# A change to a kernel

A Trainium2 kernel in raw Bass. Each change is traced through the code before it is run; then its result is given, and at the end why.

## The inputs

From the reference program:

~~~python
kernel_name = 'mk_gnn_ffn_d2_gnn_r32_cc86c4'
~~~

The reference program's inputs, by name, type and shape:

~~~text
x: float32 [256, 512]
src: int32 [4352]
dst: int32 [4352]
edge_attr_512: float32 [4352, 512]
L0_gnn_W: float32 [512, 512]
L0_gnn_b: float32 [512]
L0_gnn_diffusion_weights: float32 [4]
L0_ffn_Wr: float32 [512, 4]
L0_ffn_br: float32 [4]
L0_ffn_Wgate: float32 [4, 512, 4]
L0_ffn_bgate: float32 [4, 4]
L0_ffn_W1: float32 [16, 512, 64]
L0_ffn_W3: float32 [16, 512, 64]
L0_ffn_W2: float32 [16, 64, 512]
L1_gnn_path_coeffs: float32 [64]
L1_gnn_path_indices: int32 [64, 3]
L1_ffn_controller: float32 [512, 16, 4]
L1_ffn_f1: float32 [512, 16, 4, 32]
L1_ffn_f2: float32 [16, 4, 32, 512]
~~~

## The kernel

This version passes the check below. Parts that the changes do not touch are left out, as marked.

~~~python
import concourse.bass as bass
from concourse import mybir
from contextlib import ExitStack
def graph_and_experts(nc, x, src, dst, edge, gnn_w, gnn_b, diff_w, wr, br, wgate, bgate,
                      w1, w3, w2, coef, paths, ctrl, f1, f2, out):
    F32, BF16, I32 = mybir.dt.float32, mybir.dt.bfloat16, mybir.dt.int32
    ALU, ACT, AX = mybir.AluOpType, mybir.ActivationFunctionType, mybir.AxisListType
    P = 128
    N, D = x.shape
    H = N // P
    KC = D // P
    E = src.shape[0]
    T = E // P
    NP = coef.shape[0]
    U = 32
    NS = D // U
    G = wr.shape[1]
    EX = wgate.shape[1]
    HC = w2.shape[0] // P
    STEPS = diff_w.shape[0] - 1
    TG = 16
    NG = N // TG
    ES = ctrl.shape[1]
    FC = f2.shape[0] // P
    EQ = ES // FC
    FE = P // EQ
    PH = P // TG
    BLOCKS = [10, 14, 10]
    FIRST = [0, 10, 24]
    KEPT = [5, 5, 4]
    PT = 4
    SB = (NS * U).bit_length() - 1
    PG = 16
    NB = len(BLOCKS)
    QT = -(-T // 4)
    BMAX = max(BLOCKS)
    LATE = FIRST[2]
    SLOTS = 7
    DR = 2
    SPLIT = 5
    assert sum(BLOCKS) == T and STEPS == 3
    with ExitStack() as ctx:
        def sb(name, shape, dt=F32):
            return ctx.enter_context(nc.sbuf_tensor(name, shape, dt))
        def sem(name):
            return ctx.enter_context(nc.semaphore(name))
        psum = ctx.enter_context(nc.psum_tensor("psum", [P, 8 * 512], F32))
        bank = [psum[:, i * 512:(i + 1) * 512] for i in range(8)]
        def path_sums(k):
            return psum[:, bass.ds(k * PT + 4 * 512, PT * U)]
        xs = sb("xs", [P, H, D])
        xn = sb("xn", [P, H, D])
        edges = sb("edges", [P, T, D])
        src_t = sb("src_t", [P, H, T * P], BF16)
        big = sb("big", [P, KC * D + 2 * KC * w1.shape[1] + HC * D + T * N + 2 * T + 3 * NP])
        prod = sb("prod", [P, SLOTS, BMAX, U])
        dst_oh = sb("dst_oh", [P, DR, N])
        xparts = sb("xparts", [P, 3, H, D], BF16)
        ident = sb("ident", [P, P])
        iota_b = sb("iota_b", [P, N], BF16)
        node_id = sb("node_id", [P, H])
        zero_b = sb("zero_b", [P, P], BF16)
        coef_b = sb("coef_b", [P, NP])
        path_w = sb("path_w", [1, NP], I32)
        idx_f = sb("idx_f", [P, 2, T])
        stats = sb("stats", [P, H, 6])
        mv = sb("mv", [P, H, 2])
        rstd = sb("rstd", [P, H])
        root = sb("root", [P, H + 1])
        eps = sb("eps", [P, 1])
        small = prod[:].rearrange("p s t u -> p (s t u)")
        def carve(base, dt_size=4):
            at = [0]
            flat = base
            def take(shape, dt=F32):
                n = 1
                for s in shape:
                    n *= s
                words = n if dt != BF16 else (n + 1) // 2
                v = flat[:, at[0]:at[0] + words]
                at[0] += words
                assert at[0] <= flat.shape[1], (at[0], flat.shape)
                if dt != F32:
                    v = v.bitcast(dt)
                names = "abcd"[:len(shape)]
                if len(shape) > 1:
                    v = v.rearrange(f"p ({' '.join(names)}) -> p {' '.join(names)}",
                                    **{c: s for c, s in zip(names, shape)})
                return v
            return take
        take = carve(big[:, :])
        w_sb = take([KC, D])
        w1_sb = take([KC, w1.shape[1]])
        w3_sb = take([KC, w3.shape[1]])
        w2_sb = take([HC, D])
        src_oh = take([T, N], BF16)
        dst_ohb = take([T, N], BF16)
        idx_i = take([2, T], I32)
        path_i = take([NP, 3], I32)[0:1]
        take = carve(big[:, :])
        x1g = [take([BLOCKS[0], D]), take([BLOCKS[1], D])]
        sum_room = [take([BLOCKS[0], D]), take([BLOCKS[1] - KEPT[1], D])]
        kept_sums = [sum_room[0][:, 0:KEPT[0], :], x1g[1][:, 0:KEPT[1], :], sum_room[0][:, 0:KEPT[2], :]]
        rest_sums = [sum_room[0][:, KEPT[0]:, :], sum_room[1], sum_room[0][:, KEPT[2]:, :]]
        take = carve(x1g[1][:, KEPT[1]:, :].rearrange("p t f -> p (t f)"))
        sum_parts = take([SPLIT, 3, D], BF16)
        dst_split = take([SPLIT, N], BF16)
        late = edges[:, LATE:T, :].rearrange("p t f -> p (t f)")
        take = carve(late)
        xnT = take([KC, N])
        bias_b = take([D])
        eye = take([H, N])
        adj = take([H, N])
        cur = take([H, D])
        cmat = take([H, N])
        link_b = take([H, N], BF16)
        rsum = take([H, 1])
        rinv = take([H, 1])
        w0sum = take([H, 1])
        series, series2 = (xparts[:, k].rearrange("p h d -> p (h d)").bitcast(F32).rearrange("p (h n) -> p h n", h=H)
                           for k in range(2))
        src_bc = carve(small)([T * P], BF16)
        take = carve(late)
        take([KC, N])
        hT = take([HC, N])
        gate = [take([N]), take([N])]
        twT = take([N])
        spread = take([HC * P])
        src_b = take([T], BF16)
        ident_b = take([P], BF16)
        dw_b = take([STEPS + 1])
        route_bias = take([G + EX])
        tw_sb = take([H * EX])
        w_cat = take([KC, G + EX])
        take = carve(edges[:, 0:LATE, :].rearrange("p t f -> p (t f)"))
        f1_sb = take([KC, f1.shape[1]])
        f2_lo = take([6, D])
        ctrl_sb = take([KC, ES])
        f2_hi = carve(late)([FC - 6, D])
        take = carve(big[:, :])
        xnT2 = take([KC, N])
        logit = take([N])
        tie = take([N])
        top = take([NG])
        permT = take([N])
        permT_b = take([N], BF16)
        select = take([FC * P], BF16)
        group_of = take([PH])
        perm_bd = take([H, PH, ES])
        yT = take([KC, ES, NG])
        perm_f = take([FC, N])
        inner = take([FC, NG])
        z = take([FC, N])
        def load_words(engine, words, n):
            regs = [engine.alloc_register(f"{engine.engine.name}_word{i}") for i in range(n, n + PG)]
            engine.load(regs, path_w[0:1, n % NP:n % NP + PG])
            for i, r in enumerate(regs):
                words[n + i] = engine.snap(r, donate=True, min_val=0, max_val=2 ** (3 * SB) - 1)
        def column(words, n, k):
            v = words[n]
            if k:
                v = v // 2 ** (SB * k)
            if k < 2:
                v = v % 2 ** SB
            return nc.s_assert_within(v, 0, (NS - 1) * U,
                                      skip_runtime_bounds_check_because="segment numbers are below the segments")
        def scatter_order(b):
            tiles = [FIRST[b] + i % BLOCKS[b] for i in range(KEPT[b], KEPT[b] + BLOCKS[b])]
            return [(FIRST[b] + i, t) for i, t in enumerate(tiles)]
        def tile_sums(b, t):
            i = t - FIRST[b]
            return kept_sums[b][:, i, :] if i < KEPT[b] else rest_sums[b][:, i - KEPT[b], :]
        def scatter_paths(b):
            n = BLOCKS[b - 1] if b else 0
            return [1 + i * (NP - 4) // n for i in range(n)]
        def gather_paths(b):
            n = BLOCKS[b + 1] if b + 1 < NB else 0
            return [3 + i * (NP - 4) // n for i in range(n)]
        scatter_tile = {n: t for b in range(NB) for n, t in scatter_order(b)}
        split_tiles = [t for _, t in scatter_order(NB - 1)][BLOCKS[NB - 1] - SPLIT:]
        def gather_bank(t):
            return bank[(0, 1, 2, 4, 5, 6, 7, 3)[t % 8]] if t < BLOCKS[0] else bank[0]
        def copied_before(t):
            return (min(t, BLOCKS[0]) + 1) // 2 + max(t - BLOCKS[0], 0)
        def sum_banks(b):
            return [4, 5, 6, 7] + [1] * (KEPT[b] - PT)
        def banks_before(b):
            return sum(len(sum_banks(i)) for i in range(b))
        def perm_bank(j):
            return bank[6 + j % 2] if j < 4 else bank[j - 4]
        def f2_sb(c):
            return f2_lo[:, c, :] if c < 6 else f2_hi[:, c - 6, :]
        x_in, idx_in, w_in, w1_in, w3_in, w2_in = (sem(n) for n in
                                                   ("x_in", "idx_in", "w_in", "w1_in", "w3_in", "w2_in"))
        edge_in = [sem(f"edge_in{b}") for b in range(NB)]
        ctrl_in, f1_in, f2_in, f2b_in, small_in, stored = (sem(n) for n in ("ctrl_in", "f1_in", "f2_in", "f2b_in", "small_in", "stored"))
        bias_in, path_in, packed = sem("bias_in"), sem("path_in"), sem("packed")
        made = sem("made")
        const = sem("const")
        chain = sem("chain")
# ... lines 201 to 205 left out
        cnt_ps, link_ready, sym_ps, adj_ready = (sem(n) for n in ("cnt_ps", "link_ready", "sym_ps", "adj_ready"))
        cmat_ready, s2_ps, s3_ps, series_ready, series2_ready = (
            sem(n) for n in ("cmat_ready", "s2_ps", "s3_ps", "series_ready", "series2_ready"))
        diff_ps, relu_done = sem("diff_ps"), sem("relu_done")
        logit_ps, route_in, exp_done, tw_ready, twT_ps, twT_ready = (
            sem(n) for n in ("logit_ps", "route_in", "exp_done", "tw_ready", "twT_ps", "twT_ready"))
        up_ps, gated, hid, tw_ps, hid_w, down_ps, x2_ready = (
            sem(n) for n in ("up_ps", "gated", "hid", "tw_ps", "hid_w", "down_ps", "x2_ready"))
        part_a, part_r = sem("part_a"), sem("part_r")
        gat_ps, gathered, gathered_odd = sem("gat_ps"), sem("gathered"), sem("gathered_odd")
# ... lines 216 to 223 left out
        pf_ps, pf_ready, in_ps, in_low, in_high, z_ready, res_ps, fin = (
            sem(n) for n in ("pf_ps", "pf_ready", "in_ps", "in_low", "in_high", "z_ready", "res_ps", "fin"))
        sel_ready = sem("sel_ready")
        neg_ready, dist_made = sem("neg_ready"), sem("dist_made")
        block = ctx.enter_context(nc.Block())
        def halves(ap):
            return ap.rearrange("(h p) f -> p h f", p=P)
        def rows(ap):
            return ap.rearrange("(c p) n -> p c n", p=P)
        edge_v = edge.rearrange("(p t) f -> p t f", p=P)
        @block.sync
        def _(sp):
            sp.dma_start(idx_i[:, 0], src.rearrange("(p t) -> p t", p=P)).then_inc(idx_in, 16)
            sp.dma_start(idx_i[:, 1], dst.rearrange("(p t) -> p t", p=P)).then_inc(idx_in, 16)
            sp.dma_start(xs[:], halves(x)).then_inc(x_in, 16)
            sp.dma_start(bias_b, gnn_b.rearrange("(o n) -> o n", o=1).broadcast_to([P, D])).then_inc(bias_in, 16)
            sp.dma_start(dw_b, diff_w.rearrange("(o n) -> o n", o=1).broadcast_to([P, STEPS + 1])).then_inc(bias_in, 16)
            sp.dma_start(w_sb, rows(gnn_w)).then_inc(w_in, 16)
            sp.dma_start(w1_sb, rows(w1)).then_inc(w1_in, 16)
            sp.dma_start(w3_sb, rows(w3)).then_inc(w3_in, 16)
            sp.dma_start(w2_sb, rows(w2)).then_inc(w2_in, 16)
            for b in range(NB - 1):
                t = FIRST[b]
                sp.dma_start(edges[:, t:t + BLOCKS[b], :], edge_v[:, t:t + BLOCKS[b], :]).then_inc(edge_in[b], 16)
            sp.wait_ge(x2_ready, H)
            sp.dma_start(edges[:, LATE:T, :], edge_v[:, LATE:T, :]).then_inc(edge_in[NB - 1], 16)
            sp.wait_ge(mults, NP * (NB - 1))
            sp.dma_start(ctrl_sb, rows(ctrl)).then_inc(ctrl_in, 16)
            sp.dma_start(f1_sb, rows(f1)).then_inc(f1_in, 16)
            sp.dma_start(f2_lo, rows(f2)[:, 0:6, :]).then_inc(f2_in, 16)
            sp.wait_ge(mults, NP * NB)
            sp.dma_start(f2_hi, rows(f2)[:, 6:FC, :]).then_inc(f2b_in, 16)
            for h in range(H):
                sp.wait_ge(fin, h + 1)
                sp.dma_start(halves(out)[:, h, :], xs[:, h, :]).then_inc(stored, 16)
            sp.wait_ge(stored, 16 * H)
        @block.gpsimd
        def _(pool):
            def eye_of(ap, base, made_at):
                pool.wait_ge(made, made_at)
                return nc.gpsimd.affine_select(out=ap, in_=ap, compare_op=ALU.not_equal, fill=1.0, base=base,
                                               pattern=[[-1, ap.shape[-1]]], channel_multiplier=1)
            nc.gpsimd.memset(ident[:], 0.0).then_inc(made, 1)
            nc.gpsimd.memset(ident_b, 0.0).then_inc(made, 1)
            nc.gpsimd.memset(eye, 0.0).then_inc(made, 1)
            nc.gpsimd.memset(zero_b[:], 0.0).then_inc(const, 1)
            nc.gpsimd.iota(iota_b[:], pattern=[[1, N]], base=0, channel_multiplier=0,
                           allow_small_or_imprecise_dtypes=True).then_inc(const, 1)
            nc.gpsimd.iota(node_id[:], pattern=[[P, H]], base=0, channel_multiplier=1,
                           allow_small_or_imprecise_dtypes=True).then_inc(const, 1)
            nc.gpsimd.memset(eps[:], 1e-5).then_inc(const, 1)
            eye_of(ident[:], 0, 1).then_inc(const, 1)
            eye_of(ident_b, 0, 2).then_inc(const, 1)
            for h in range(H):
                eye_of(eye[:, h, :], P * h, 3).then_inc(const, 1)
            pool.wait_ge(xn_ready, 2 * H)
            nc.gpsimd.memset(spread[0:EX, :], 0.0).then_inc(made, 1)
            pool.wait_ge(made, 4)
            sp_v = spread[0:EX, :].rearrange("k (e j) -> k e j", e=EX)
            nc.gpsimd.affine_select(out=sp_v, in_=sp_v, compare_op=ALU.not_equal, fill=1.0, base=0,
                                    pattern=[[-1, EX], [0, HC * P // EX]], channel_multiplier=1).then_inc(sel_ready, 1)
            def clear(b):
                if b == 0:
                    pool.wait_ge(x2_ready, H)
                if b >= 2:
                    pool.wait_ge(scattered, FIRST[b - 1])
                nc.gpsimd.memset(rest_sums[b], 0.0).then_inc(cleared, 1)
            clear(0)
            clear(1)
            for b in range(NB):
                if b + 2 < NB:
                    clear(b + 2)
            pool.wait_ge(x3_ready, H)
            nc.gpsimd.memset(select[0:ES, :], 0.0).then_inc(made, 1)
            nc.gpsimd.memset(group_of, 1.0).then_inc(made, 1)
            nc.gpsimd.iota(tie[0:ES, :].rearrange("p (g t) -> p g t", t=TG), pattern=[[0, NG], [1, TG]], base=0,
                           channel_multiplier=0, allow_small_or_imprecise_dtypes=True).then_inc(sel_ready, 1)
            pool.wait_ge(made, 6)
            nc.gpsimd.affine_select(out=group_of, in_=group_of, compare_op=ALU.is_ge, fill=0.0, base=0,
                                    pattern=[[-TG, PH]], channel_multiplier=1).then_inc(made, 1)
            pool.wait_ge(made, 7)
            nc.gpsimd.affine_select(out=group_of, in_=group_of, compare_op=ALU.is_ge, fill=0.0, base=TG - 1,
                                    pattern=[[TG, PH]], channel_multiplier=-1).then_inc(sel_ready, 1)
            se_v = select[0:ES, :].rearrange("k (e j) -> k e j", e=ES)
            nc.gpsimd.affine_select(out=se_v, in_=se_v, compare_op=ALU.not_equal, fill=1.0, base=0,
                                    pattern=[[-1, ES], [0, FE]], channel_multiplier=1).then_inc(sel_ready, 1)
        @block.scalar
        def _(act):
            act.dma_start(route_bias[:, 0:G], br.rearrange("(o n) -> o n", o=1).broadcast_to([P, G])).then_inc(small_in, 16)
            act.dma_start(route_bias[:, G:], bgate.rearrange("(o n) -> o n", o=1).broadcast_to([P, EX])).then_inc(small_in, 16)
            act.dma_start(w_cat[:, :, 0:G], rows(wr)).then_inc(small_in, 16)
            act.dma_start(w_cat[:, :, G:], rows(wgate)).then_inc(small_in, 16)
            act.dma_start(coef_b[:], coef.rearrange("(o n) -> o n", o=1).broadcast_to([P, NP])).then_inc(small_in, 16)
            act.dma_start(path_i, paths.rearrange("(o n) k -> o n k", o=1)).then_inc(path_in, 16)
            def root_of_variance(n, h):
                act.wait_ge(var_ready, H * n + h + 1)
                nc.scalar.activation(root[:, h:h + 1], mv[:, h, 1:2], ACT.Sqrt, bias=eps[:]).then_inc(root_ready, 1)
            def copy_xnT(stage, to):
                act.wait_ge(xnT_ps, 2 * stage + 1)
                nc.scalar.activation(to[:, 0:2, :].rearrange("p c n -> p (c n)"), bank[0], ACT.Copy)\
                    .then_inc(xnT_ready, 1)
            act.wait_ge(const, 4)
            def copy_broadcast(lo, hi):
                for q in range(lo, hi):
                    n = min(4, T - 4 * q) * P
                    act.wait_ge(bc_ps, q + 1)
                    nc.scalar.activation(src_bc[:, q * 512:q * 512 + n], bank[6 + q % 2][:, 0:n], ACT.Copy)\
                        .then_inc(bc_copied, 1)
            nc.scalar.activation(root[:, H:H + 1], eps[:], ACT.Sqrt)
            copy_broadcast(0, 3)
            for h in range(H):
                root_of_variance(0, h)
            copy_broadcast(3, QT)
            copy_xnT(0, xnT)
            act.wait_ge(xnT_ps, 2)
            nc.scalar.activation(xnT[:, 2:4, :].rearrange("p c n -> p (c n)"), bank[1], ACT.Copy).then_inc(xnT_ready, 1)
            act.wait_ge(xnT_ready, 2)
            for h in range(H):
                act.wait_ge(diff_ps, h + 1)
                nc.scalar.activation(xn[:, h, :], bank[6 + h], ACT.Relu, scale=rinv[:, h, :]).then_inc(relu_done, 1)
            for h in range(H):
                root_of_variance(1, h)
            copy_xnT(1, xnT)
            act.wait_ge(route_in, 1)
            nc.scalar.activation(small[:, 0:40], small[:, 0:40], ACT.Exp).then_inc(exp_done, 1)
            for c in range(HC):
                act.wait_ge(up_ps, c + 1)
                if c >= 2:
                    act.wait_ge(hid, c - 1)
# ... lines 353 to 360 left out
            def copy_gathered(t):
                b = 0 if t < FIRST[1] else 1 if t < FIRST[2] else 2
                act.wait_ge(gat_ps, t + 1)
                if b >= 2 and t == FIRST[b]:
                    act.wait_ge(mults, NP * (b - 1))
                nc.scalar.activation(x1g[b % 2][:, t - FIRST[b], :], gather_bank(t), ACT.Copy).then_inc(gathered, 1)
            dists = [0]
            def make_one_hot(to, t, done):
                nc.scalar.activation(to, iota_b[:], ACT.Abs, bias=idx_f[:, 0, t:t + 1]).then_inc(dist_made, 1)
                dists[0] += 1
                act.wait_ge(dist_made, dists[0])
                nc.scalar.activation(to, to, ACT.Relu, scale=-1.0, bias=1.0).then_inc(done, 1)
            def one_hot(n):
                if n >= DR:
                    act.wait_ge(scattered, n - DR + 1)
                make_one_hot(dst_oh[:, n % DR, :], scatter_tile[n], dst_made)
# ... lines 377 to 381 left out
            for b in range(NB):
# ... lines 383 to 393 left out
                for i, q in enumerate(sum_banks(b)):
                    act.wait_ge(block_ps, banks_before(b) + i + 1)
                    if i < PT:
                        nc.scalar.activation(
                            kept_sums[b][:, 0:PT, i * P:(i + 1) * P].rearrange("p t (k u) -> p k t u", u=U),
                            bank[q].rearrange("p (k t u) -> p k t u", t=PT, u=U), ACT.Copy).then_inc(block_out, 1)
                    else:
                        nc.scalar.activation(kept_sums[b][:, i, :], bank[q], ACT.Copy).then_inc(block_out, 1)
            act.wait_ge(sums, NP * NB)
# ... lines 403 to 415 left out
            def copy_perm(lo, hi):
                for j in range(lo, hi):
                    act.wait_ge(pf_ps, j + 1)
                    nc.scalar.activation(perm_f[:, 2 * j:2 * j + 2, :].rearrange("p c n -> p (c n)"), perm_bank(j),
                                         ACT.Copy).then_inc(pf_ready, 1)
# ... lines 421 to 436 left out
        def _(dve):
            links = [0]
            lns = [0]
            def link(ins):
                links[0] += 1
                ins.then_inc(chain, 1)
                dve.wait_ge(chain, links[0])
            def variance(h):
                link(nc.vector.bn_stats(out=stats[:, h, :], in_=xs[:, h, :]))
                nc.vector.bn_aggr(out=mv[:, h, :], in_=stats[:, h, :]).then_inc(var_ready, 1)
            def normalise(h):
                lns[0] += 1
                dve.wait_ge(root_ready, lns[0])
                link(nc.vector.reciprocal(rstd[:, h:h + 1], root[:, h:h + 1]))
                nc.vector.tensor_scalar(xn[:, h, :], xs[:, h, :], mv[:, h, 0:1], rstd[:, h:h + 1],
                                        ALU.subtract, ALU.mult).then_inc(xn_ready, 1)
            def copy_xnT(stage, to):
                dve.wait_ge(xnT_ps, 2 * stage + 2)
                nc.vector.tensor_copy(to[:, 2:4, :].rearrange("p c n -> p (c n)"), bank[1]).then_inc(xnT_ready, 1)
            def one_hots(lo, hi):
                for t in range(lo, hi):
                    nc.vector.tensor_scalar(src_oh[:, t, :], iota_b[:], idx_f[:, 0, t:t + 1], None, ALU.is_equal)\
                        .then_inc(onehot, 1)
                    nc.vector.tensor_scalar(dst_ohb[:, t, :], iota_b[:], idx_f[:, 1, t:t + 1], None, ALU.is_equal)\
                        .then_inc(onehot, 1)
# ... lines 462 to 485 left out
            def src_one_hots(lo, hi):
                for q in range(lo, hi):
                    n = min(4, T - 4 * q) * P
                    dve.wait_ge(bc_copied, q + 1)
                    for h in range(H):
                        nc.vector.tensor_scalar(src_t[:, h, q * 512:q * 512 + n], src_bc[:, q * 512:q * 512 + n],
                                                node_id[:, h:h + 1], None, ALU.is_equal).then_inc(src_made, 1)
# ... lines 493 to 535 left out
            R = H * (1 + G)
            sm = [0]
            def room(n):
                v = small[:, sm[0]:sm[0] + n]
                sm[0] += n
                return v
# ... lines 542 to 544 left out
            link(nc.vector.tensor_tensor(prob.rearrange("p (h k) -> p h k", h=H),
                                         bank[6][:, 0:R * G].rearrange("p (h k) -> p h k", h=H),
                                         route_bias.rearrange("p (o k) -> p o k", o=1).broadcast_to([P, H, G + EX]), ALU.add))
            mx = room(R).rearrange("p (r o) -> p r o", o=1)
            link(nc.vector.tensor_reduce(mx, p2, AX.X, ALU.max))
            nc.vector.tensor_tensor(p2, p2, mx.broadcast_to([P, R, G]), ALU.subtract).then_inc(route_in, 1)
            dve.wait_ge(exp_done, 1)
            link(nc.vector.tensor_reduce(mx, p2, AX.X, ALU.add))
            link(nc.vector.reciprocal(mx, mx))
            link(nc.vector.tensor_tensor(p2, p2, mx.broadcast_to([P, R, G]), ALU.mult))
            def pairs():
                return room(R * G * G).rearrange("p (r i j) -> p r i j", i=G, j=G)
            gt, eq = pairs(), pairs()
            low = room(G * G).rearrange("p (i j) -> p i j", j=G)
            for i in range(G):
                for j in range(G):
                    last = nc.vector.memset(low[:, i, j:j + 1], 1.0 if j < i else 0.0)
            link(last)
            pj = p2.rearrange("p r (o k) -> p r o k", o=1).broadcast_to([P, R, G, G])
            pi = p2.rearrange("p r (k o) -> p r k o", o=1).broadcast_to([P, R, G, G])
            link(nc.vector.tensor_tensor(gt, pj, pi, ALU.is_gt))
            link(nc.vector.tensor_tensor(eq, pj, pi, ALU.is_equal))
            link(nc.vector.tensor_tensor(
                eq.rearrange("p r i j -> p r (i j)"), eq.rearrange("p r i j -> p r (i j)"),
                low.rearrange("p (o i) j -> p o (i j)", o=1).broadcast_to([P, R, G * G]), ALU.mult))
            link(nc.vector.tensor_tensor(gt, gt, eq, ALU.add))
            rank = room(R * G).rearrange("p (r k) -> p r k", k=G)
            link(nc.vector.tensor_reduce(rank.rearrange("p r (k o) -> p r k o", o=1), gt, AX.X, ALU.add))
            first, second = (room(R * G).rearrange("p (r k) -> p r k", k=G) for _ in range(2))
            s1, s2, keep = (room(R).rearrange("p (r o) -> p r o", o=1) for _ in range(3))
            link(nc.vector.scalar_tensor_tensor(out=first, in0=rank, scalar=0.0, in1=p2, op0=ALU.is_equal, op1=ALU.mult))
            link(nc.vector.scalar_tensor_tensor(out=second, in0=rank, scalar=1.0, in1=p2, op0=ALU.is_equal, op1=ALU.mult))
            link(nc.vector.tensor_reduce(s1, first, AX.X, ALU.add))
            link(nc.vector.tensor_reduce(s2, second, AX.X, ALU.add))
            link(nc.vector.tensor_tensor(keep, s1, s2, ALU.add))
            link(nc.vector.tensor_scalar(keep, keep, 0.9, None, ALU.is_le))
            link(nc.vector.tensor_tensor(s2, s2, keep, ALU.mult))
            link(nc.vector.tensor_tensor(second, second, keep.broadcast_to([P, R, G]), ALU.mult))
            link(nc.vector.tensor_tensor(first, first, second, ALU.add))
            link(nc.vector.scalar_tensor_tensor(out=s1, in0=s1, scalar=1e-9, in1=s2, op0=ALU.add, op1=ALU.add))
            link(nc.vector.reciprocal(s1, s1))
            link(nc.vector.tensor_tensor(first, first, s1.broadcast_to([P, R, G]), ALU.mult))
            tw = tw_sb.rearrange("p (h g k) -> p h g k", h=H, g=G)
            fh = first.rearrange("p (h r) k -> p h r k", h=H)
            for h in range(H):
                nc.vector.scalar_tensor_tensor(
                    out=tw[:, h], in0=fh[:, h, 0, :].rearrange("p (k o) -> p k o", o=1).broadcast_to([P, G, G]),
                    scalar=float(G) ** -0.5, in1=fh[:, h, 1:, :], op0=ALU.mult, op1=ALU.mult).then_inc(tw_ready, 1)
            def hidden(c):
                dve.wait_ge(gated, c + 1)
                nc.vector.tensor_tensor(hT[:, c, :], gate[c % 2], bank[2 + c % 4][:, N:2 * N], ALU.mult).then_inc(hid, 1)
            for c in range(HC):
                if c == 2:
                    dve.wait_ge(twT_ps, 1)
                    nc.vector.tensor_copy(twT[0:EX, :], bank[7][0:EX, 0:N]).then_inc(twT_ready, 1)
                hidden(c)
                for j in {5: (0,), 6: (1,), 7: (2, 3)}.get(c, ()):
                    dve.wait_ge(tw_ps, j + 1)
                    dve.wait_ge(hid, 2 * j + 2)
                    v = hT[:, 2 * j:2 * j + 2, :].rearrange("p c n -> p (c n)")
                    nc.vector.tensor_tensor(v, v, bank[(0, 1, 6, 7)[j]], ALU.mult).then_inc(hid_w, 1)
            for h in range(H):
                dve.wait_ge(down_ps, h + 1)
                nc.vector.tensor_tensor(xs[:, h, :], xs[:, h, :], bank[2 + h], ALU.add).then_inc(x2_ready, 1)
                dve.wait_ge(x2_ready, h + 1)
                variance(h)
                normalise(h)
                for k in range(2):
                    dve.wait_ge(part_a, 2 * h + k + 1)
                    dve.wait_ge(xn_ready, 2 * H + h + 1)
                    if k:
                        dve.wait_ge(part_r, 2 * h + 1)
                    nc.vector.tensor_tensor((xn, xparts[:, 2])[k][:, h, :], xn[:, h, :], xparts[:, k, h, :], ALU.subtract)\
                        .then_inc(part_r, 1)
            words = {}
            load_words(dve, words, 0)
            for t in range(1, BLOCKS[0], 2):
                dve.wait_ge(gat_ps, t + 1)
                nc.vector.tensor_copy(x1g[0][:, t, :], gather_bank(t)).then_inc(gathered_odd, 1)
            dve.wait_ge(gathered_odd, BLOCKS[0] // 2)
            for b in range(NB):
                tiles, p0 = BLOCKS[b], NP * b
                xg, es = x1g[b % 2], rest_sums[b]
                dve.wait_ge(gathered, copied_before(FIRST[b] + tiles))
                dve.wait_ge(edge_in[b], 16)
                dve.wait_ge(cleared, b + 1)
                def multiply(p):
                    i1, i2 = column(words, p0 + p, 0), column(words, p0 + p, 1)
                    if p0 + p >= SLOTS:
                        dve.wait_ge(psums, p0 + p + 1 - SLOTS)
                    nc.vector.scalar_tensor_tensor(
                        out=prod[:, (p0 + p) % SLOTS, 0:tiles], in0=xg[:, 0:tiles, bass.ds(i1, U)], scalar=coef_b[:, p:p + 1],
                        in1=edges[:, FIRST[b]:FIRST[b] + tiles, bass.ds(i2, U)],
                        op0=ALU.mult, op1=ALU.mult).then_inc(mults, 1)
                def add(p):
                    to = column(words, p0 + p, 2)
                    if p == 0:
                        dve.wait_ge(mults, p0 + p + 1)
                    if p0 + p:
                        dve.wait_ge(sums, p0 + p)
                    v = es[:, :, bass.ds(to, U)]
                    nc.vector.tensor_tensor(v, v, prod[:, (p0 + p) % SLOTS, KEPT[b]:tiles], ALU.add).then_inc(sums, 1)
                multiply(0)
                for p in range(NP):
                    if p + 1 < NP:
# ... lines 650 to 670 left out
            copy_xnT(2, xnT2)
            dve.wait_ge(sel_ready, 4)
            dve.wait_ge(lg_ps, 1)
            link(nc.vector.scalar_tensor_tensor(out=logit[0:ES, :], in0=tie[0:ES, :], scalar=1e-6 / (TG - 1),
# ... lines 675 to 710 left out
        def _(pe):
            mm = nc.tensor.matmul
            def keep_warm(to, n):
                for _ in range(n):
                    mm(to[:, 0:N], zero_b[:], iota_b[:], start=True, stop=True)
            def transpose_xn(stage):
                for h in range(H):
                    if stage:
                        keep_warm(bank[5], ((34, 6), (18, 12))[stage - 1][h])
                    pe.wait_ge(xn_ready, H * (stage if stage < 2 else 3) + h + 1)
                    for kc in range(KC):
                        last = nc.tensor.transpose(bank[kc // 2][:, (kc % 2) * N + h * P:(kc % 2) * N + (h + 1) * P],
# ... lines 723 to 730 left out
            def broadcast(q):
                if q >= 2:
                    pe.wait_ge(bc_copied, q - 1)
                for t in range(4 * q, min(4 * q + 4, T)):
                    last = mm(bank[6 + q % 2][:, (t % 4) * P:(t % 4 + 1) * P], src_b[:, t:t + 1].broadcast_to([P, P]),
                              ident_b, start=True, stop=True)
                last.then_inc(bc_ps, 1)
            def count(lo, hi):
                for t in range(lo, hi):
                    pe.wait_ge(onehot, 2 * (t + 1))
                    for h in range(H):
                        last = mm(bank[4 + h][:, 0:N], src_oh[:, t, h * P:(h + 1) * P], dst_ohb[:, t, :],
                                  start=t == 0, stop=t == T - 1)
                if hi == T:
                    last.then_inc(cnt_ps, 1)
# ... lines 746 to 753 left out
            def project(h):
                for kc in range(KC):
                    last = mm(bank[2 + h], xnT[:, kc, h * P:(h + 1) * P], w_sb[:, kc, :], start=kc == 0, stop=kc == KC - 1)
                last.then_inc(h_ps, 1)
            def square(to, left, right, done, ready):
                for h in range(H):
                    for c in range(H):
                        pe.wait_ge(ready, c + 1)
                        last = mm(to[:, h * N:(h + 1) * N], left[:, c, h * P:(h + 1) * P], right[:, c, :],
                                  start=c == 0, stop=c == H - 1)
                last.then_inc(done, 1)
            count(T // 4, T // 2)
            project(0)
            count(T // 2, T)
            pe.wait_ge(link_ready, H)
            for h in range(H):
                for c in range(H):
                    o = bank[0][:, h * N + c * P:h * N + (c + 1) * P]
                    mm(o, ident_b, link_b[:, h, c * P:(c + 1) * P], start=True, stop=False)
                    last = mm(o, link_b[:, c, h * P:(h + 1) * P], ident_b, start=False, stop=True)
            last.then_inc(sym_ps, 1)
            project(1)
            square(bank[1], adj, cmat, s2_ps, cmat_ready)
            square(bank[4], cmat, series2, s3_ps, series2_ready)
            pe.wait_ge(h_ready, H)
            pe.wait_ge(bc_copied, QT)
            for h in range(H):
                for c in range(H):
                    pe.wait_ge(series_ready, c + 1)
                    last = mm(bank[6 + h], series[:, c, h * P:(h + 1) * P], cur[:, c, :], start=c == 0, stop=c == H - 1)
                last.then_inc(diff_ps, 1)
            transpose_xn(1)
            pe.wait_ge(small_in, 16 * 5)
            for h in range(H):
                for kc in range(KC):
                    last = mm(bank[6][:, h * (G + EX):(h + 1) * (G + EX)], xnT[:, kc, h * P:(h + 1) * P], w_cat[:, kc, :],
                              start=kc == 0, stop=kc == KC - 1)
            last.then_inc(logit_ps, 1)
            pe.wait_ge(w1_in, 16)
            pe.wait_ge(w3_in, 16)
            for c in range(HC):
                if c >= 4:
                    pe.wait_ge(hid, c - 3)
                for n, w in enumerate((w1_sb, w3_sb)):
                    for kc in range(KC):
                        last = mm(bank[2 + c % 4][:, n * N:(n + 1) * N], w[:, kc, c * P:(c + 1) * P], xnT[:, kc, :],
                                  start=kc == 0, stop=kc == KC - 1)
                last.then_inc(up_ps, 1)
                if c == 4:
                    pe.wait_ge(tw_ready, H)
                    for h in range(H):
                        last = nc.tensor.transpose(bank[7][0:EX, h * P:(h + 1) * P], tw_sb[:, h * EX:(h + 1) * EX], ident[:])
                    last.then_inc(twT_ps, 1)
                for j in {5: (0,), 6: (1, 2), 7: (3,)}.get(c, ()):
                    pe.wait_ge(twT_ready, 1)
                    pe.wait_ge(sel_ready, 1)
                    for i in (2 * j, 2 * j + 1):
                        last = mm(bank[(0, 1, 6, 7)[j]][:, (i % 2) * N:(i % 2 + 1) * N], spread[0:EX, i * P:(i + 1) * P],
                                  twT[0:EX, :], start=True, stop=True)
                    last.then_inc(tw_ps, 1)
            pe.wait_ge(w2_in, 16)
            for h in range(H):
                for c in range(HC):
                    if h == 0 and c % 2 == 0:
                        pe.wait_ge(hid_w, c // 2 + 1)
                    last = mm(bank[2 + h], hT[:, c, h * P:(h + 1) * P], w2_sb[:, c, :], start=c == 0, stop=c == HC - 1)
                last.then_inc(down_ps, 1)
            def gather_part(t, h, k):
                last = mm(gather_bank(t), src_t[:, h, t * P:(t + 1) * P], xparts[:, k, h, :],
                          start=h == 0 and k == 0, stop=h == H - 1 and k == 2)
                if h == H - 1 and k == 2:
                    last.then_inc(gat_ps, 1)
            def gather(t):
                if t >= BLOCKS[0] or t % 2 == 0:
                    pe.wait_ge(gathered, copied_before(t) if t >= BLOCKS[0] else copied_before(t - 7))
                else:
                    pe.wait_ge(gathered_odd, (t - 7) // 2)
                for h in range(H):
                    for k in range(3):
                        gather_part(t, h, k)
            def scatter(b, n, t):
                if t == FIRST[b]:
                    pe.wait_ge(block_out, banks_before(b + 1))
                pe.wait_ge(dst_made, n + 1)
                for h in range(H):
                    last = mm(bank[2 + h], dst_oh[:, n % DR, h * P:(h + 1) * P], tile_sums(b, t), start=n == 0, stop=False)
                last.then_inc(scattered, 1)
            def scatter_split(i):
                pe.wait_ge(dst_split_made, i + 1)
                pe.wait_ge(lo_done, i + 1)
                for h in range(H):
                    for k in range(3):
                        last = mm(bank[2 + h], dst_split[:, i, h * P:(h + 1) * P], sum_parts[:, i, k, :],
                                  start=False, stop=i == SPLIT - 1 and k == 2)
                    if i == SPLIT - 1:
                        last.then_inc(half_done, 1)
            pe.wait_ge(src_made, 2 * QT)
            pe.wait_ge(part_a, 2)
            pe.wait_ge(part_r, 2)
            pe.wait_ge(x2_ready, 1)
            for t in range(8):
                if t == 7:
                    pe.wait_ge(x2_ready, H)
                for k in range(3):
                    gather_part(t, 0, k)
            for k in range(3):
                pe.wait_ge((part_a, part_a, part_r)[k], (3, 4, 4)[k])
                for t in range(8):
# ... lines 862 to 867 left out
            for b in range(NB):
                gathers = list(range(FIRST[b + 1], FIRST[b + 1] + BLOCKS[b + 1])) if b + 1 < NB else []
                scatters = scatter_order(b - 1) if b else []
                scatter_at, gather_at = scatter_paths(b), gather_paths(b)
                if b:
                    pe.wait_ge(block_out, banks_before(b))
                    pe.wait_ge(sums, NP * b)
                else:
                    pe.wait_ge(gathered, copied_before(BLOCKS[0]))
                    pe.wait_ge(gathered_odd, BLOCKS[0] // 2)
                for q in sum_banks(b):
                    mm(bank[q], zero_b[:], src_t[:, 0, 0:512], start=True, stop=False)
                for p in range(NP):
                    to = column(words, NP * b + p, 2)
                    pe.wait_ge(mults, NP * b + p + 1)
                    slot = (NP * b + p) % SLOTS
                    last = mm(path_sums(to), ident[:], prod[:, slot, 0:PT].rearrange("p t u -> p (t u)"),
                              start=False, stop=False, skip_group_check=True)
                    if KEPT[b] > PT:
                        last = mm(psum[:, bass.ds(to + 512, U)], ident[:], prod[:, slot, PT, :],
                                  start=False, stop=False, skip_group_check=True)
                    last.then_inc(psums, 1)
                    if p in scatter_at:
# ... lines 891 to 895 left out
                for q in sum_banks(b):
                    mm(bank[q], zero_b[:], src_t[:, 0, 0:512], start=False, stop=True).then_inc(block_ps, 1)
            pe.wait_ge(sums, NP * NB)
            for n, t in scatter_order(NB - 1)[:BLOCKS[NB - 1] - SPLIT]:
# ... lines 900 to 904 left out
            for kc in range(KC):
                last = mm(bank[4][0:ES, 0:N], ctrl_sb[:, kc, :], xnT2[:, kc, :], start=kc == 0, stop=kc == KC - 1)
            last.then_inc(lg_ps, 1)
            keep_warm(bank[7], 18)
# ... lines 909 to 912 left out
            def spread_perm(lo, hi):
                for j in range(lo, hi):
                    if j in (2, 3):
                        pe.wait_ge(pf_ready, j - 1)
                    for c in (2 * j, 2 * j + 1):
                        last = mm(perm_bank(j)[:, (c % 2) * N:(c % 2 + 1) * N], select[0:ES, c * P:(c + 1) * P],
                                  permT_b[0:ES, :], start=True, stop=True)
                    last.then_inc(pf_ps, 1)
            spread_perm(0, 2)
            keep_warm(bank[3], 4)
            pe.wait_ge(bd_ready, H)
            for i in range(2 * KC):
                if i >= 4:
                    pe.wait_ge((y_even, y_odd)[i % 2], (i - 4) // 2 + 1)
                mm(bank[i % 4], xn[:, i % 2, (i // 2) * P:(i // 2 + 1) * P], perm_bd[:, i % 2].rearrange("p g e -> p (g e)"),
                   start=True, stop=True).then_inc(y_ps, 1)
            spread_perm(2, 4)
            pe.wait_ge(y_even, KC)
            pe.wait_ge(y_odd, KC)
            pe.wait_ge(f1_in, 16)
            for c in range(FC):
                for kc in range(KC):
                    last = mm(bank[4 + c // 8][:, (c % 8) * EQ * NG:(c % 8 + 1) * EQ * NG], f1_sb[:, kc, c * P:(c + 1) * P],
                              yT[:, kc, c * EQ:(c + 1) * EQ, :].rearrange("p e g -> p (e g)"), start=kc == 0, stop=kc == KC - 1)
                if c % 8 == 7:
# ... lines 938 to 943 left out
            for h in range(H):
                for c in range(FC):
                    if h == 0 and c % 2 == 0:
                        pe.wait_ge(z_ready, c // 2 + 1)
                    last = mm(bank[6 + h], z[:, c, h * P:(h + 1) * P], f2_sb(c), start=c == 0, stop=c == FC - 1)
                last.then_inc(res_ps, 1)
def kernel(**inputs):
# ... lines 951 to 954 left out
    E, D, HID = a["L0_ffn_W1"].shape
# ... lines 956 to 966 left out
    args = [nc.dram_tensor(f"in_{k}", v.shape, mybir.dt.from_np(v.dtype), kind="ExternalInput").ap()
            for k, v in arrays.items()]
    out = nc.dram_tensor("out", a["x"].shape, mybir.dt.float32, kind="ExternalOutput").ap()
# ... lines 970 to 973 left out
~~~

## The check

Each version is built for the chip and then run in the instruction-level simulator with its race detector on. The run must end, and the outputs must be finite and agree with the reference within bounds. A version can fail by a data race, a semaphore race, a deadlock, NaN or inf, wrong values, a read of memory that it has not written, or a refusal by the build. The simulator fills memory that was never written with NaN and refuses most reads of bytes that still belong to an earlier tile.

## Change 1, to the kernel above

~~~diff
--- before.py
+++ after.py
@@ -25,6 +25,9 @@
     EQ = ES // FC
     FE = P // EQ
     PH = P // TG
+    ROWQ = 4
+    RQ = P // ROWQ
+    EQX = EX // ROWQ
     BLOCKS = [10, 14, 10]
     FIRST = [0, 10, 24]
     KEPT = [5, 5, 4]
@@ -125,7 +128,7 @@
         hT = take([HC, N])
         gate = [take([N]), take([N])]
         twT = take([N])
-        spread = take([HC * P])
+        spread = take([EQX, HC * P // EX])
         src_b = take([T], BF16)
         ident_b = take([P], BF16)
         dw_b = take([STEPS + 1])
@@ -277,11 +280,12 @@
             for h in range(H):
                 eye_of(eye[:, h, :], P * h, 3).then_inc(const, 1)
             pool.wait_ge(xn_ready, 2 * H)
-            nc.gpsimd.memset(spread[0:EX, :], 0.0).then_inc(made, 1)
-            pool.wait_ge(made, 4)
-            sp_v = spread[0:EX, :].rearrange("k (e j) -> k e j", e=EX)
-            nc.gpsimd.affine_select(out=sp_v, in_=sp_v, compare_op=ALU.not_equal, fill=1.0, base=0,
-                                    pattern=[[-1, EX], [0, HC * P // EX]], channel_multiplier=1).then_inc(sel_ready, 1)
+            nc.gpsimd.memset(spread, 0.0).then_inc(made, 1)
+            for j in range(ROWQ):
+                pool.wait_ge(made, 4 + j)
+                nc.gpsimd.affine_select(out=spread, in_=spread, compare_op=ALU.not_equal, fill=1.0, base=-j * (RQ + EQX),
+                                        pattern=[[-1, EQX], [0, HC * P // EX]], channel_multiplier=1)\
+                    .then_inc(sel_ready if j == ROWQ - 1 else made, 1)
             def clear(b):
                 if b == 0:
                     pool.wait_ge(x2_ready, H)
@@ -298,10 +302,10 @@
             nc.gpsimd.memset(group_of, 1.0).then_inc(made, 1)
             nc.gpsimd.iota(tie[0:ES, :].rearrange("p (g t) -> p g t", t=TG), pattern=[[0, NG], [1, TG]], base=0,
                            channel_multiplier=0, allow_small_or_imprecise_dtypes=True).then_inc(sel_ready, 1)
-            pool.wait_ge(made, 6)
+            pool.wait_ge(made, 6 + ROWQ - 1)
             nc.gpsimd.affine_select(out=group_of, in_=group_of, compare_op=ALU.is_ge, fill=0.0, base=0,
                                     pattern=[[-TG, PH]], channel_multiplier=1).then_inc(made, 1)
-            pool.wait_ge(made, 7)
+            pool.wait_ge(made, 7 + ROWQ - 1)
             nc.gpsimd.affine_select(out=group_of, in_=group_of, compare_op=ALU.is_ge, fill=0.0, base=TG - 1,
                                     pattern=[[TG, PH]], channel_multiplier=-1).then_inc(sel_ready, 1)
             se_v = select[0:ES, :].rearrange("k (e j) -> k e j", e=ES)
@@ -596,9 +600,10 @@
             for c in range(HC):
                 if c == 2:
                     dve.wait_ge(twT_ps, 1)
-                    nc.vector.tensor_copy(twT[0:EX, :], bank[7][0:EX, 0:N]).then_inc(twT_ready, 1)
+                    for j in range(ROWQ):
+                        nc.vector.tensor_copy(twT[j * RQ:j * RQ + EX, :], bank[7][0:EX, 0:N]).then_inc(twT_ready, 1)
                 hidden(c)
-                for j in {5: (0,), 6: (1,), 7: (2, 3)}.get(c, ()):
+                for j in {5: (0, 1, 2), 7: (3,)}.get(c, ()):
                     dve.wait_ge(tw_ps, j + 1)
                     dve.wait_ge(hid, 2 * j + 2)
                     v = hT[:, 2 * j:2 * j + 2, :].rearrange("p c n -> p (c n)")
@@ -804,13 +809,16 @@
                     for h in range(H):
                         last = nc.tensor.transpose(bank[7][0:EX, h * P:(h + 1) * P], tw_sb[:, h * EX:(h + 1) * EX], ident[:])
                     last.then_inc(twT_ps, 1)
-                for j in {5: (0,), 6: (1, 2), 7: (3,)}.get(c, ()):
-                    pe.wait_ge(twT_ready, 1)
+                if c == 5:
+                    pe.wait_ge(twT_ready, ROWQ)
                     pe.wait_ge(sel_ready, 1)
-                    for i in (2 * j, 2 * j + 1):
-                        last = mm(bank[(0, 1, 6, 7)[j]][:, (i % 2) * N:(i % 2 + 1) * N], spread[0:EX, i * P:(i + 1) * P],
-                                  twT[0:EX, :], start=True, stop=True)
-                    last.then_inc(tw_ps, 1)
+                    for i in range(HC // ROWQ):
+                        for j in range(ROWQ):
+                            last = mm(bank[(0, 1, 6, 7)[j]][:, i * N:(i + 1) * N],
+                                      spread[j * RQ:j * RQ + EX, 2 * i:2 * i + 2, :].rearrange("k e n -> k (e n)"),
+                                      twT[j * RQ:j * RQ + EX, :], start=True, stop=True)
+                            if i == HC // ROWQ - 1:
+                                last.then_inc(tw_ps, 1)
             pe.wait_ge(w2_in, 16)
             for h in range(H):
                 for c in range(HC):
~~~

### Trace

1. The diff, hunk by hunk.
 - Constants `ROWQ`, `RQ`, `EQX`.
 - `spread` goes from `[HC * P]` to `[EQX, HC * P // EX]` in the second carve over `late`; every later `take` there moves.
 - Pool: `spread` is cleared on all partitions and gets four `affine_select`s; `made` and `sel_ready` counts.
 - Pool: later `made` waits become `6 + ROWQ - 1` and `7 + ROWQ - 1`.
 - Vector: four `twT` copies from bank 7; the multiply schedule becomes `{5: (0, 1, 2), 7: (3,)}`.
 - Tensor: all spread matmuls run at c == 5, in four row groups, into banks 0, 1, 6, 7.

2. Sizes. `xnT[:, 2:4, :]` fills the upper half, and two N-wide rows fill a 512-word bank, so N = 256, H = 2, KC = 4, D = 512. `small[:, 0:40]` holds R*G = 2(1+G)G, so G = 4. The `tw` view then gives EX = 16, and four pairs of `hT` chunks give HC = 8. Hence RQ = 32, EQX = 4, and `spread` shrinks from 1024 words to 4*64 = 256.

3. Are the contents of `spread` right? The fill is where p - e - 36j = 0, so p = 32j + 4j + e: row 4j+e of quadrant j, the expert index. Chunk 2j+i covers experts 4j+2i and 4j+2i+1, which is `spread[..., 2 * i:2 * i + 2, :]`. For j=3, i=1 these are experts 14 and 15, at partitions 110 and 111, inside 96..111. The values are right.

4. Semaphore `made`: three early memsets give 3, and the `spread` memset gives 4. Trip j=0 waits 4 and makes 5; j=1 waits 5 and makes 6; j=2 waits 6 and makes 7; j=3 waits 7 and raises `sel_ready` to 1. The `select` and `group_of` memsets make 9; the wait is 6+3 = 9. The next select makes 10; the wait is 7+3 = 10. These agree.

5. Can the new schedule block? Vector at c=2 waits `twT_ps` 1. Tensor's c=4 needs `hid` 1, which `hidden(0)` gives. Tensor's c=5 needs `hid` 2, given by `hidden(1)`, then waits `twT_ready` 4, and the four copies follow `twT_ps`. Vector at c=5 waits `tw_ps` 1, 2, 3 and `hid` 2, 4, 6; `hidden(5)` has made 6. Tensor's c=6 and c=7 need `hid` 3 and 4. At c=7, `hid` 8 is met. No cycle appears.

6. Do the row groups collide in PSUM? Each j has its own bank, so two row tiles never share one. The Trainium skill's PSUM page allows no two row tiles in one bank at once, and this keeps that rule. Bank 7 is read by the four copies before `pe.wait_ge(twT_ready, ROWQ)` lets j=3 write it. Bank 6's logits are read by Vector ahead of `tw_ready`, which Tensor awaited at c=4. Operand starts 0, 32, 64, 96 are legal row positions on the TensorE page.

7. The carve is the remaining place. Do the moved names meet anything in the first carve over the same `late` bytes? First carve, in words: `xnT` 0–1024, `bias_b` to 1536, `eye` to 2048, `adj` to 2560, `cur` to 3584, `cmat` to 4096, `link_b` ([2, 256] BF16, 256 words) 4096–4352, then `rsum`, `rinv`, `w0sum` to 4358.

8. Second carve before the change: `hT` 1024–3072, `gate` to 3584, `twT` to 3840, `spread` 3840–4864. Then `src_b` (17 words), `ident_b` (64), `dw_b` (4), `route_bias` (20), `tw_sb` (32), `w_cat` (80) end at 5081 of 5120. All six small names lay above 4358, clear of the first carve. The wide `spread` kept them there.

9. After the change `spread` ends at 4096. So `src_b` is 4096–4113, `ident_b` 4113–4177, `dw_b` 4177–4181, `route_bias` 4181–4201, `tw_sb` 4201–4233, `w_cat` 4233–4313. All of these lie inside `link_b`, 4096–4352.

10. Are the lifetimes disjoint? `ident_b` is built by Pool at the start, and `w_cat` and `route_bias` are loaded at the start by `act.dma_start(...)` with `small_in`. The consumers come late: `w_cat` is read after `pe.wait_ge(small_in, 16 * 5)`, past the diffusion, and `route_bias` later still. `link_b` is written in between, before `pe.wait_ge(link_ready, H)`. The symmetrising matmuls even take both as operands: `mm(o, ident_b, link_b[:, h, ...])`. The identity is overwritten by link values there. Lifetimes overlap.

11. What orders the two writers? The write of `link_b` is among left-out lines, so its own waits are unseen. In the printed code the only wait on `small_in` before routing is Tensor's, issued after the sym matmuls that read `link_b`. Nothing printed orders the `w_cat` and `route_bias` DMA writes against the `link_b` writes, or against the matmul reads of `link_b`. The DMA page makes only the full completion count show that data has landed. That is an unordered write-write pair and an unordered write-read pair.

12. Weighing. The row packing, counts and bank use hold. The shrunken `spread` drops live constants onto `link_b`. Even with a hidden wait on the loads, the identity and routing weights would be clobbered and values would be wrong. With the race detector on, the unordered DMA against `link_b` accesses is expected to be met first, before any comparison of outputs. The forecast is a data race, with wrong values as the runner-up.

Verdict before the run: it fails with a data race (chance of passing: 4 in 100).

### Result

The version failed with a data race.

~~~text
RaceCondition: Single-core race (core 0)
WRITE(edges) without proper synchronization with prior op WRITE(edges) that updates small_in to 16, but this WRITE only waited on small_in >= 0. The prior op is SDMA packets on HWDGE queue of Activation (qActDynamicHW) engines 0,1,2,3,4,5,6,7,8,9,10,11,12,13,14,15 (#0 on engine 0).
Prior Instruction I-137 : ACT DMACopy out=[dt.float32@edges_set+16469:[[17408, 128], [1, 4]]] in=[dt.float32@in_br_set:[[0, 128], [1, 4]]] queue=qActDynamicHW mode=Copy oob_is_err=True cce_op=AluOpType.bypass single_packet=False ant_dge_precooked=True  update:S[small_in]+=16
Current Instruction I-590 : DVE TensorScalarPtr wait:S[cnt_ps]>=1 out=[dt.bfloat16@edges_set+32768:[[34816, 128], [1, 256]]] in=[dt.float32@psum_set+2048:[[4096, 128], [1, 256]], 0.5] op0=AluOpType.is_gt reverse0=False op1=AluOpType.bypass reverse1=False apply_transpose=False is_tensor_scalar_addr=False is_scalar_tensor_tensor=False is_tensor_tensor_scan=False negate_second_output=False  update:S[link_ready]++1
~~~

## Trying a fix

Steps 9 to 11 found it. I-137, the `br` load, starts at word 16469 = 12288 + 4181, `route_bias`; I-590 starts at BF16 element 32768, word 16384 = 12288 + 4096, `link_b`. A repair can return the six early names to their places above word 4358.

~~~diff
--- before.py
+++ after.py
@@ -130,4 +130,5 @@
         twT = take([N])
         spread = take([EQX, HC * P // EX])
+        take([(EX - EQX) * (HC * P // EX)])
         src_b = take([T], BF16)
         ident_b = take([P], BF16)
~~~

The gap is 12*64 = 768 words, so `src_b` starts at 4864 again and `w_cat` ends at 5081 of 5120, clear of `link_b` and the three names behind it. `spread` stays at 3840 to 4096, packed. The risk is a second fault in the packing itself: 16-row operands at partitions 32, 64 and 96, or the clearing of all partitions over old `cmat`. That clear still waits for `xn_ready` at 2 * H, so this weighs little. Chance of passing: 89 in 100.

The patched version passed the check.

The run confirms that the padding takes the early names off `link_b`; the patched version was not run on a chip. The patch cures the fault and adds no order. It gives up the 768 words that the narrower `spread` had freed, and keeps the row packing. Of the "six early names", `tw_sb` is not early: Vector fills it at routing, after `link_b` is used.

## Why change 1 failed

The rule is that two names carved over the same bytes need disjoint lifetimes and an order between the uses of one and those of the other; it comes from the two `carve(late)` blocks and the message. Distance protected these lines before, not a semaphore. On a chip, loads landing first would lose `route_bias` and `w_cat` to link values, and `ident_b`, built early, would be overwritten before the symmetrising matmuls read it. That is not run.

The trace in hindsight. The forecast of a data race was right. Steps 8 and 9 decided it with the carve sums, and step 11 named the pair of writers and the missing wait. Step 11 could not see the waits of the `link_b` write, which stands in left-out lines; the message settled that: the write carries a wait on `cnt_ps`, and had waited on `small_in` only for 0. The wrong values expected in step 12 were not reached by the failing run. The patched version puts the small names back at 4864 and above, and its pass supports the row-group packing and counts of steps 3 to 6 in the simulator, though not on a chip.

To carry over. When a `take` in a carve that aliases another carve's bytes is resized, recompute the offsets of every later name and compare them with the other carve's live range. A large buffer may be the only thing keeping early-loaded constants clear of it.
